# A change to a kernel

A Trainium2 kernel in Tile. Each change is traced through the code before it is run; then its result is given, and at the end why.

## The inputs

From the reference program:

~~~python
kernel_name = 'mk_conv_preact_d2_conv_nchw32_4fd965'
def setup_inputs(seed: int = 0):
    np.random.seed(seed)
    _w = jnp.asarray
    def _rec_inputs():
        import jax
        import jax.numpy as jnp
        _gk = jax.random.key(seed)
        x = -0.00033 + 1 * jax.random.normal(jax.random.fold_in(_gk, 1), (8, 32, 252, 252), jnp.float32)
        return x
    x = _rec_inputs()
    def _L0_conv_setup():
        import jax, jax.numpy as jnp
        import numpy as np
        key = jax.random.key(seed)
        k1, k2 = jax.random.split(key)
        x = jax.random.normal(k1, (8, 32, 252, 252), dtype=jnp.float32)
        weight = jax.random.normal(k2, (32, 32, 5, 5), dtype=jnp.float32)
        return {'x': x, 'weight': weight}
    _L0_conv_all = _L0_conv_setup()
    _L0_conv_in = {k: v for k, v in _L0_conv_all.items() if k in ('weight', )}
    del _L0_conv_all
    def _L1_conv_setup():
        import jax, jax.numpy as jnp
        import numpy as np
        key = jax.random.key(seed)
        k1, k2 = jax.random.split(key)
        x = jax.random.normal(k1, (8, 32, 252, 252), dtype=jnp.float32)
        weight = jax.random.normal(k2, (32, 32, 5, 5), dtype=jnp.float32)
        return {'x': x, 'weight': weight}
    _L1_conv_all = _L1_conv_setup()
    _L1_conv_in = {k: v for k, v in _L1_conv_all.items() if k in ('weight', )}
    del _L1_conv_all
    return {
        "x": x,
        "L0_conv_weight": _L0_conv_in["weight"],
        "L1_conv_weight": _L1_conv_in["weight"],
    }
~~~

## The kernel

This version passes the check below.

~~~python
from contextlib import ExitStack
import concourse.bass as bass
import concourse.tile as tile
from concourse import mybir
from concourse.masks import make_identity
from concourse._compat import with_exitstack
F32 = mybir.dt.float32
BF16 = mybir.dt.bfloat16
AF = mybir.ActivationFunctionType
ALU = mybir.AluOpType
AX = mybir.AxisListType
E = mybir.EngineType
P = 128
Q = 32
EPS = 1e-5
SLOT = 15.3
@with_exitstack
def tile_conv_preact_x2(ctx: ExitStack, tc: tile.TileContext, x: bass.AP, w0: bass.AP, w1: bass.AP, out: bass.AP):
    nc = tc.nc
    B, C, H, W = x.shape
    K = w0.shape[1]
    assert (C, K, H, W) == (32, 5, 252, 252)
    NB = H // 2
    NT = 4
    ROWS = 4 * NT
    NCH = 8
    WIN = (NB + 2, NB + 3)
    WOUT = (NB, NB + 1)
    WMAX = WIN[1]
    NPIX = NB * NB
    PIECE = 1134
    NPIECE = NPIX // PIECE
    NU = 6 * 3 * P
    const = ctx.enter_context(tc.tile_pool(name="const", bufs=1))
    xpool = ctx.enter_context(tc.tile_pool(name="xpool", bufs=2))
    spool = ctx.enter_context(tc.tile_pool(name="spool", bufs=2))
    ypool = ctx.enter_context(tc.tile_pool(name="ypool", bufs=9))
    tpool = ctx.enter_context(tc.tile_pool(name="tpool", bufs=5))
    vpool = ctx.enter_context(tc.tile_pool(name="vpool", bufs=1))
    cpool = ctx.enter_context(tc.tile_pool(name="cpool", bufs=2))
    wpool = ctx.enter_context(tc.tile_pool(name="wpool", bufs=3))
    opool = ctx.enter_context(tc.tile_pool(name="opool", bufs=2))
    small = ctx.enter_context(tc.tile_pool(name="small", bufs=2))
    dram = ctx.enter_context(tc.tile_pool(name="dram", bufs=1, space=bass.MemoryType.DRAM))
    psum = ctx.enter_context(tc.tile_pool(name="psum", bufs=4, space=bass.MemoryType.PSUM))
    V, A, G, T, S = nc.vector, nc.scalar, nc.gpsimd, nc.tensor, nc.sync
    stt = V.scalar_tensor_tensor
    table = []
    def at(t: float, fn, *args, **kw):
        table.append((t, len(table), fn, args, kw))
    def ps_tile(name: str):
        return psum.tile([P, 2, 512], F32, tag="ps", name=name)
    def quad(cp: int, rp: int) -> slice:
        q = 2 * cp + rp
        return slice(q * Q, (q + 1) * Q)
    quads = [(cp, rp) for cp in range(2) for rp in range(2)]
    halves = [slice(0, 64), slice(64, 128)]
    def runs(rows):
        got = []
        for i, r in enumerate(rows):
            if got and r == got[-1][1] + 2 * got[-1][2]:
                got[-1][2] += 1
            else:
                got.append([i, r, 1])
        return got
    def image_row(r: int) -> int:
        if r < 0:
            return -r if r == -1 else 0
        return {252: 250, 253: 249, 254: 2, 255: 3, 256: 3}.get(r, r)
    xs, xtail = {}, {}
    def load(b: int, c: int, lo: int, n: int):
        if lo == ROWS:
            xtail[b] = small.tile([P, 2, 256], F32, tag="xtail", name=f"xtail_{b}")
        elif lo == 0:
            xs[b, c] = xpool.tile([P, ROWS, 256], F32, tag="xs", name=f"xs_{b}_{c}")
        t = xtail[b] if lo == ROWS else xs[b, c][:, lo : lo + n]
        q0 = c * ROWS + lo
        for cp, rp in quads[: 2 if once(b, c) else 4]:
            rows = [image_row(2 * (q0 + i) - 3 + rp) for i in range(n)]
            for i, r, m in runs(rows):
                S.dma_start(t[quad(cp, rp), i : i + m, 1 - cp : 1 - cp + W], x[b, :, r : r + 2 * m - 1 : 2, :])
    def borders(b: int, c: int, lo: int, n: int):
        t = xtail[b] if lo == ROWS else xs[b, c][:, lo : lo + n]
        G.tensor_copy(t[0:64, :, 0:255:254], t[0:64, :, 2:251:248])
        if once(b, c):
            G.tensor_copy(t[0:64, :, 253:254], t[0:64, :, 251:252])
            G.tensor_copy(t[0:64, :, 255:256], t[0:64, :, 3:4])
        else:
            G.tensor_copy(t[64:128, :, 252:253], t[64:128, :, 250:251])
            G.tensor_copy(t[64:128, :, 254:255], t[64:128, :, 2:3])
    def even_columns(b: int, c: int, lo: int, n: int):
        t = xs[b, c][:, lo : lo + n]
        A.copy(t[64:128, :, 0:256:2], t[0:64, :, 1:256:2])
    def once(b: int, c: int) -> bool:
        return b == 0 and c < 3
    def parts(b: int, c: int):
        if b == 0 and c < 3:
            return (((0, ROWS),), ((0, 2), (2, 14)), ((0, 2), (2, 14)))[c]
        return ((0, ROWS),) + (((ROWS, 2),) if c == NCH - 1 else ())
    ident = const.tile([P, P], F32, tag="ident", name="ident")
    member = const.tile([P, C // 2], F32, tag="member", name="member")
    member2 = const.tile([P, C // 2], F32, tag="member2", name="member2")
    avg = {}
    coef = const.tile([P, 5], F32, tag="coef", name="coef")
    eye = const.tile([P, Q], F32, tag="eye", name="eye")
    resid = const.tile([P, 6, Q], F32, tag="resid", name="resid")
    def matrices():
        avg_yy = const.tile([P, 4, C // 2, 2], F32, tag="avg_yy", name="avg_yy")
        avg_sy = const.tile([P, 4, C // 2, 2], F32, tag="avg_sy", name="avg_sy")
        avg_ss = const.tile([P, C // 2, 8], F32, tag="avg_ss", name="avg_ss")
        V.tensor_reduce(member, ident.rearrange("p (g j) -> p g j", j=8), axis=AX.X, op=ALU.add)
        for q in range(4):
            for e in range(2):
                G.tensor_scalar(avg_sy[:, q, :, e], member, 1.0 / 8, None, ALU.mult)
        for j in range(8):
            G.tensor_scalar(avg_ss[:, :, j], member, 1.0 / 8, None, ALU.mult)
        V.tensor_reduce(member2, ident.rearrange("p (q g e) -> p g q e", q=4, e=2), axis=AX.XY, op=ALU.add)
        for q in range(4):
            for e in range(2):
                G.tensor_scalar(avg_yy[:, q, :, e], member2, 1.0 / 8, None, ALU.mult)
        avg["yy"] = avg_yy.rearrange("p q g e -> p (q g e)")
        avg["sy"] = avg_sy.rearrange("p q g e -> p (q g e)")
        avg["ss"] = avg_ss.rearrange("p g j -> p (g j)")
        for i, v in enumerate((1.0, -3.0, 3.0, 6.0, -1.0)):
            V.memset(coef[:, i : i + 1], v)
    GR = ((0.25, -1 / 6, -1 / 6, 1 / 24, 1 / 24, 0.0), (0.0, -1 / 6, 1 / 6, 1 / 12, -1 / 12, 0.0))
    def residual():
        V.tensor_reduce(eye, ident.rearrange("p (q o) -> p o q", o=Q), axis=AX.X, op=ALU.add)
        for cp, rp in quads:
            for k in range(6):
                G.tensor_scalar(resid[quad(cp, rp), k, :], eye[quad(cp, rp), :], GR[1 - rp][k], None, ALU.mult)
    stats, norm = {}, {}
    def begin_sums(b: int, l: int):
        n = (NPIECE, NCH)[l]
        stats[b, l] = (
            small.tile([P, 2, n], F32, tag=f"acc{l}", name=f"acc_{b}_{l}"),
            small.tile([P, 1], F32, tag=f"negk{l}", name=f"negk_{b}_{l}"),
        )
    def first_sum(b: int, l: int, i: int, n: int, src, junk, reduce: bool = False):
        if i == 0:
            begin_sums(b, l)
        acc, negk = stats[b, l]
        if reduce:
            V.tensor_reduce(acc[:, 0, i : i + 1], src, axis=AX.X, op=ALU.add)
        else:
            A.activation(junk, src, AF.Identity, accum_out=acc[:, 0, i : i + 1])
        if i == 0:
            V.tensor_scalar(negk, acc[:, 0, 0:1], -1.0 / n, None, ALU.mult)
    def second_sum(b: int, l: int, i: int, src, junk):
        acc, negk = stats[b, l]
        A.activation(junk, src, AF.Square, bias=negk, accum_out=acc[:, 1, i : i + 1])
    pieces = {}
    def load_piece(b: int, i: int):
        src = x[b].rearrange("ch h w -> (ch h w)").rearrange("(p n) -> p n", p=P)
        if b == 0:
            t = ypool.tile([P, PIECE], F32, tag="y", name=f"st_{b}_{i}")
        else:
            t = spool.tile([P, PIECE], F32, tag="st", name=f"st_{b}_{i}")
        S.dma_start(t, src[:, i * PIECE : (i + 1) * PIECE])
        pieces[b, i] = t
    def piece_sums(b: int, i: int, reduce: bool = False):
        t = pieces.pop((b, i))
        first_sum(b, 0, i, PIECE, t, t, reduce)
        second_sum(b, 0, i, t, t)
    SUMMED = (0, 3, 6, 8, 10, 12)
    OTHERS = tuple(i for i in range(NPIECE) if i not in SUMMED)
    bn = const.tile([P, 3 * len(OTHERS), 6], F32, tag="bn", name="bn")
    def first_sums(i: int):
        t = pieces[0, i]
        if i in SUMMED:
            j = SUMMED.index(i)
            junk = vpool.tile([P, PIECE], BF16, tag="junk", name=f"junk_0_{i}")
            first_sum(0, 0, j, PIECE, t, junk)
            second_sum(0, 0, j, t, junk)
        else:
            j, n = OTHERS.index(i), PIECE // 3
            for k in range(3):
                V.bn_stats(bn[:, 3 * j + k, :], t[:, k * n : (k + 1) * n])
    def summed_moments():
        n, f = len(SUMMED) * PIECE, len(SUMMED) / NPIECE
        acc, negk = stats[0, 0]
        tot = tiny("tot", 0, 0, 2)
        V.tensor_reduce(tot, acc[:, :, 0 : len(SUMMED)], axis=AX.X, op=ALU.add)
        mv = tiny("mva", 0, 0, 2)
        V.tensor_scalar(mv, tot, 1.0 / n, None, ALU.mult)
        dk = tiny("dk", 0, 0)
        V.tensor_add(dk, mv[:, 0:1], negk)
        nvar = tiny("nvara", 0, 0)
        stt(nvar, dk, dk, mv[:, 1:2], ALU.mult, ALU.subtract)
        V.tensor_scalar(nvar, nvar, f, None, ALU.mult)
        chain[0, 0] = [mv, nvar]
    def first_mean():
        f = len(OTHERS) / NPIECE
        mva, nvara = chain[0, 0]
        ba = tiny("ba", 0, 0, 2)
        V.bn_aggr(ba, bn)
        diff = tiny("diff", 0, 0)
        V.tensor_sub(diff, ba[:, 0:1], mva[:, 0:1])
        mv = tiny("mv", 0, 0, 2)
        stt(mv[:, 0:1], diff, f, mva[:, 0:1], ALU.mult, ALU.add)
        chain[0, 0] = [mv, nvara, diff, ba]
    def first_variance():
        f = len(OTHERS) / NPIECE
        mv, nvara, diff, ba, pm = chain[0, 0]
        sq = tiny("sq", 0, 0)
        stt(sq, diff, -f * (1 - f), diff, ALU.mult, ALU.mult)
        nvar = tiny("nvar", 0, 0)
        stt(nvar, ba[:, 1:2], -f, nvara, ALU.mult, ALU.add)
        V.tensor_add(nvar, nvar, sq)
        chain[0, 0] = [mv, nvar, pm]
    def root_table():
        t = tiny("std", 0, 0)
        A.activation(t, coef[:, 0:1], AF.Sqrt)
    def tiny(name: str, b: int, l: int, n: int = 1):
        return small.tile([P, n], F32, tag=name, name=f"{name}_{b}_{l}")
    chain = {}
    def moments(b: int, l: int):
        acc, negk = stats.pop((b, l))
        tot = tiny("tot", b, l, 2)
        V.tensor_reduce(tot, acc, axis=AX.X, op=ALU.add)
        mv = tiny("mv", b, l, 2)
        V.tensor_scalar(mv, tot, 1.0 / NPIX, None, ALU.mult)
        dk = tiny("dk", b, l)
        V.tensor_add(dk, mv[:, 0:1], negk)
        nvar = tiny("nvar", b, l)
        stt(nvar, dk, dk, mv[:, 1:2], ALU.mult, ALU.subtract)
        chain[b, l] = [mv, nvar]
    spare = []
    def group_mean(b: int, l: int):
        mv = chain[b, l][0]
        pm = spare[-1][:, 1, 509:511]
        T.matmul(pm[:, 0:1], avg[("ss", "yy")[l]], mv[:, 0:1], start=True, stop=True)
        if l == 0:
            T.matmul(pm[:, 1:2], avg["sy"], mv[:, 0:1], start=True, stop=True)
        chain[b, l].append(pm)
    def deviations(b: int, l: int):
        mv, nvar, pm = chain[b, l]
        n = 2 - l
        mean = tiny("mean", b, l, 2)
        V.tensor_copy(mean[:, 0:n], pm[:, 0:n])
        m = tiny(f"means{l}", b, l, 5)
        V.tensor_scalar(m, coef, mean[:, n - 1 : n], None, ALU.mult)
        dev = tiny("dev", b, l)
        V.tensor_sub(dev, mv[:, 0:1], mean[:, 0:1])
        sq = tiny("sq", b, l)
        stt(sq, dev, dev, nvar, ALU.mult, ALU.subtract)
        norm[b, l] = [None, m]
        chain[b, l] = [sq]
    def group_var(b: int, l: int):
        pv = spare[-1][:, 1, 511:512]
        T.matmul(pv, avg[("sy", "yy")[l]], chain[b, l][0], start=True, stop=True)
        chain[b, l] = [pv]
    def variance(b: int, l: int):
        var = tiny("var", b, l)
        V.tensor_scalar(var, chain[b, l][0], EPS, None, ALU.add)
        std = tiny("std", b, l)
        A.activation(std, var, AF.Sqrt)
        chain[b, l] = [var, std]
    def inverse(b: int, l: int):
        var, std = chain.pop((b, l))
        inv = tiny("inv", b, l)
        V.reciprocal(inv, std)
        fix = tiny("fix", b, l)
        V.tensor_mul(fix, inv, inv)
        V.tensor_mul(fix, fix, var)
        V.tensor_scalar(fix, fix, -0.5, 1.5, ALU.mult, ALU.add)
        rstd = tiny(f"rstd{l}", b, l)
        V.tensor_mul(rstd, inv, fix)
        norm[b, l][0] = rstd
    def finish_stats(b: int, l: int, *times):
        for t, fn in zip(times, (moments, group_mean, deviations, group_var, variance, inverse)):
            at(t, fn, b, l)
    udram, uraw, wraw, scaled = {}, {}, {}, {}
    def load_weights(l: int, eng):
        t = ypool.tile([P, K, K, C], F32, tag="y", name=f"wraw{l}")
        for q in range(4):
            eng.dma_start(t[q * Q : (q + 1) * Q], (w0, w1)[l])
        wraw[l] = t
    def fill_blocks(l: int, blocks, v):
        for cp, rp in quads:
            for cq, rq in quads:
                rr = [i for i in range(3) if 0 <= 2 * i - rp + rq < K]
                cc = [i for i in range(3) if 0 <= 2 * i - cp + cq < K]
                a, e = 2 * rr[0] - rp + rq, 2 * cc[0] - cp + cq
                n, m = len(rr), len(cc)
                to = (2 * cq + rq) * Q
                v.tensor_copy(
                    blocks[quad(cp, rp), rr[0] : rr[0] + n, cc[0] : cc[0] + m, to : to + Q],
                    wraw[l][quad(cp, rp), a : a + 2 * n - 1 : 2, e : e + 2 * m - 1 : 2, :],
                )
                yield
    def first_blocks():
        blocks = wraw["b"] = ypool.tile([P, 3, 3, P], F32, tag="y", name="blocks0")
        G.memset(blocks, 0.0)
        for _ in fill_blocks(0, blocks, G):
            pass
    def first_transform():
        blocks = wraw["b"]
        u = uraw[0] = wpool.tile([P, 6, 3, P], F32, tag="u", name="uraw0")
        g2, g1, g0 = (blocks[:, i] for i in range(3))
        A.activation(u[:, 0], g0, AF.Copy, scale=0.25)
        A.copy(u[:, 5], g2)
        t = vpool.tile([P, 2, 3, P], F32, tag="s", name="g_sums")
        V.tensor_add(t[:, 0], g0, g2)
        V.tensor_add(u[:, 1], t[:, 0], g1)
        V.tensor_sub(u[:, 2], g1, t[:, 0])
        stt(t[:, 1], g2, 4.0, g0, ALU.mult, ALU.add)
        stt(u[:, 3], g1, 2.0, t[:, 1], ALU.mult, ALU.add)
        stt(u[:, 4], g1, -2.0, t[:, 1], ALU.mult, ALU.add)
        for k, f in ((2, 1 / 6), (4, 1 / 24), (1, -1 / 6), (3, 1 / 24)):
            A.activation(u[:, k], u[:, k], AF.Copy, scale=f)
    def transform_weights(l: int, v):
        blocks = ypool.tile([P, 3, 3, P], F32, tag="y", name=f"blocks{l}")
        v.memset(blocks, 0.0)
        yield from fill_blocks(l, blocks, v)
        u = wpool.tile([P, 6, 3, P], F32, tag="u", name=f"uraw{l}")
        g2, g1, g0 = (blocks[:, i] for i in range(3))
        for fn, *args in (
            (v.tensor_scalar, u[:, 0], g0, 0.25, None, ALU.mult),
            (v.tensor_copy, u[:, 5], g2),
            (v.tensor_add, u[:, 3], g0, g2),
            (v.tensor_add, u[:, 1], u[:, 3], g1),
            (v.tensor_scalar, u[:, 1], u[:, 1], -1 / 6, None, ALU.mult),
            (v.tensor_sub, u[:, 2], g1, u[:, 3]),
            (v.tensor_scalar, u[:, 2], u[:, 2], 1 / 6, None, ALU.mult),
            (v.tensor_scalar, g2, g2, 4.0, None, ALU.mult),
            (v.tensor_add, g0, g0, g2),
            (v.tensor_scalar, g1, g1, 2.0, None, ALU.mult),
            (v.tensor_add, u[:, 3], g0, g1),
            (v.tensor_scalar, u[:, 3], u[:, 3], 1 / 24, None, ALU.mult),
            (v.tensor_sub, u[:, 4], g0, g1),
            (v.tensor_scalar, u[:, 4], u[:, 4], 1 / 24, None, ALU.mult),
        ):
            fn(*args)
            yield
        uraw[l] = u
        while True:
            yield
    def keep_weights(l: int):
        d = dram.tile([P, NU], F32, tag=f"ud{l}", name=f"ud{l}")
        A.dma_start(d, uraw[l].rearrange("p k c q -> p (k c q)"))
        udram[l] = d
    def fetch_weights(b: int, l: int):
        u = wpool.tile([P, 6, 3, P], F32, tag="u", name=f"u_{b}_{l}")
        S.dma_start(u.rearrange("p k c q -> p (k c q)"), udram[l])
        scaled[b, l] = u
    def add_residual(eng, u, ks):
        for cp, rp in quads:
            to = (2 * (1 - cp) + (1 - rp)) * Q
            dst = u[quad(cp, rp), ks, 1 + cp, to : to + Q]
            eng.tensor_add(dst, dst, resid[quad(cp, rp), ks])
    def scale_weights(b: int, l: int):
        flat = scaled[b, l].rearrange("p k c q -> p (k c q)")
        A.activation(flat, flat, AF.Copy, scale=norm[b, l][0])
    pairs = (slice(2, 5, 2), slice(1, 4, 2), slice(0, 6, 5))
    def scale_points(b: int, l: int, ks: slice):
        u, f = scaled[b, l], "p k c q -> p k (c q)"
        A.activation(u[:, ks].rearrange(f), u[:, ks].rearrange(f), AF.Copy, scale=norm[b, l][0])
    def first_weights(ks: slice):
        if (0, 0) not in scaled:
            scaled[0, 0] = wpool.tile([P, 6, 3, P], F32, tag="u", name="u_0_0")
        u, f = scaled[0, 0], "p k c q -> p k (c q)"
        dst, src = u[:, ks].rearrange(f), uraw[0][:, ks].rearrange(f)
        if ks.start == 2:
            V.tensor_scalar(dst, src, norm[0, 0][0], None, ALU.mult)
        else:
            A.activation(dst, src, AF.Copy, scale=norm[0, 0][0])
    ts = {}
    ytile, ytail = {}, {}
    def transform(t0: float, b: int, l: int, c: int, late: float = 0):
        wi = WIN[l]
        got = {}
        def differences():
            v = vpool.tile([P, ROWS, wi], F32, tag="v", name=f"v_{b}_{l}_{c}")
            u1 = vpool.tile([P, NT, wi], F32, tag="u1", name=f"u1_{b}_{l}_{c}")
            u2 = vpool.tile([P, NT, wi], F32, tag="u2", name=f"u2_{b}_{l}_{c}")
            if l == 0:
                t = xs.pop((b, c))[:, :, 0:256:2]
                nxt = (xs[b, c + 1] if c + 1 < NCH else xtail[b])[:, :, 0:256:2]
            else:
                t = ytile[b, c]
                nxt = ytile[b, c + 1] if c + 1 < NCH else ytail[b]
            V.tensor_sub(v[:, 0 : ROWS - 2], t[:, 2:ROWS], t[:, 0 : ROWS - 2])
            stt(u1, t[:, 1:ROWS:4], -4.0, t[:, 3:ROWS:4], ALU.mult, ALU.add)
            stt(u2[:, 0 : NT - 1], t[:, 2 : ROWS - 4 : 4], -4.0, t[:, 4:ROWS:4], ALU.mult, ALU.add)
            V.tensor_sub(v[:, ROWS - 2 : ROWS], nxt[:, 0:2], t[:, ROWS - 2 : ROWS])
            stt(u2[:, NT - 1], t[:, ROWS - 2], -4.0, nxt[:, 0], ALU.mult, ALU.add)
            got.update(v=v.rearrange("p (t i) w -> p t i w", i=4), u1=u1, u2=u2)
        def points24():
            t = tpool.tile([P, 2, NT, wi], F32, tag="t", name=f"t24_{b}_{l}_{c}")
            V.tensor_sub(t[:, 0], got["u2"], got["u1"])
            stt(t[:, 1], got["v"][:, :, 1], -2.0, got["v"][:, :, 2], ALU.mult, ALU.add)
            ts[b, l, c] = {0: t}
        def point3():
            t = tpool.tile([P, 2, NT, wi], F32, tag="t", name=f"t13_{b}_{l}_{c}")
            stt(t[:, 1], got["v"][:, :, 1], 2.0, got["v"][:, :, 2], ALU.mult, ALU.add)
            ts[b, l, c][1] = t
        def point1():
            stt(ts[b, l, c][1][:, 0], got["u2"], norm[b, l][1][:, 3:4], got["u1"], ALU.add, ALU.add)
        def points05():
            t = tpool.tile([P, NT, 2, wi], F32, tag="t", name=f"t05_{b}_{l}_{c}")
            stt(t, got["v"][:, :, 0:2], -4.0, got["v"][:, :, 2:4], ALU.mult, ALU.add)
            ts[b, l, c][2] = t
        for dt, fn in ((0, differences), (3.6, points24), (4.9, point3), (5.5 + late, point1), (6.2, points05)):
            at(t0 + dt, fn)
    def conv(t0: float, b: int, l: int, c: int, nth: int):
        wo = WOUT[l]
        n = NT * wo
        got = {}
        def product(k: int):
            which, e = {2: (0, 0), 4: (0, 1), 1: (1, 0), 3: (1, 1), 0: (2, 0), 5: (2, 1)}[k]
            if e == 0:
                got[which] = ps_tile(f"m{which}_{b}_{l}_{c}")
                if which == 0:
                    spare[:] = [got[which]]
            ps, u, t = got[which], scaled[b, l], ts[b, l, c][which]
            rhs = t[:, :, e] if which == 2 else t[:, e]
            dst = ps[:, e, 0:n].rearrange("p (t w) -> p t w", t=NT)
            for i in range(3):
                T.matmul(dst, u[:, k, 2 - i, :], rhs[:, :, i : i + wo], start=(i == 0), stop=(i == 2))
        def rows(a):
            return a.rearrange("p (t w) -> p t w", t=NT)
        def yrow(i: int):
            cols = slice(1, 1 + wo) if l == 0 else slice(0, wo)
            return got["y"][:, i:ROWS:4, cols]
        def evacuate(e: int):
            if e == 0:
                got["d"] = cpool.tile([P, 2, n], F32, tag="d", name=f"d_{b}_{l}_{c}")
            m = norm[b, l][1]
            A.activation(got["d"][:, e], got[0][:, e, 0:n], AF.Identity, bias=m[:, (1, 0)[e] : (2, 1)[e]])
        def sums():
            got["s"] = vpool.tile([P, 2, n], F32, tag="s", name=f"s_{b}_{l}_{c}")
            V.tensor_add(got["s"], got[1][:, :, 0:n], got["d"])
        def differences():
            V.tensor_sub(got["d"], got[1][:, :, 0:n], got["d"])
        def middle():
            s, d = got["s"], got["d"]
            got["y"] = ypool.tile([P, ROWS, (WMAX, wo)[l]], F32, tag="y", name=f"y_{b}_{l}_{c}")
            if l == 0:
                ytile[b, c] = got["y"]
            stt(yrow(1), rows(d[:, 1]), 2.0, rows(d[:, 0]), ALU.mult, ALU.add)
            stt(yrow(2), rows(s[:, 1]), 4.0, rows(s[:, 0]), ALU.mult, ALU.add)
            V.tensor_add(s[:, 0], s[:, 0], s[:, 1])
            stt(d[:, 0], d[:, 1], 8.0, d[:, 0], ALU.mult, ALU.add)
        def outer(e: int):
            src, i = ("s", "d")[e], 3 * e
            stt(yrow(i), rows(got[2][:, e, 0:n]), norm[b, l][1][:, 2 + e : 3 + e], rows(got[src][:, 0]), ALU.add, ALU.add)
        for i, k in enumerate((2, 4, 1, 3, 0, 5)):
            at(t0 + 2.55 * i, product, k)
        at(t0 + 3.5, evacuate, 0)
        at(t0 + 6.2, evacuate, 1)
        at(t0 + 10.2, sums)
        at(t0 + 11.4, differences)
        at(t0 + 12.6, middle)
        at(t0 + SLOT - (2 if (b, l, c) == order[-1] else 0), outer, 0)
        at(t0 + SLOT, outer, 1)
        (keep if l == 0 else store)(t0 + SLOT + 1.5, b, c, got)
    def keep(t0: float, b: int, c: int, got):
        lo, hi = (1 if c == 0 else 0), (ROWS - 1 if c == NCH - 1 else ROWS)
        def stat(which: int):
            src = got["y"][:, lo:hi, 1 : 1 + NB]
            if which == 0:
                got["junk"] = vpool.tile([P, ROWS, NB], BF16, tag="junk", name=f"junk_{b}_{c}")
                first_sum(b, 1, c, (hi - lo) * NB, src, got["junk"][:, lo:hi])
            else:
                second_sum(b, 1, c, src, got["junk"][:, lo:hi])
        def reflect():
            y, copy = got["y"], A.copy
            copy(y[:, :, 0:1], y[:, :, 1:2])
            copy(y[0:64, :, NB + 1 : NB + 2], y[0:64, :, NB : NB + 1])
            copy(y[64:128, :, NB + 1 : NB + 2], y[64:128, :, NB - 1 : NB])
            copy(y[:, :, NB + 2 : NB + 3], y[:, :, 2:3])
            if c == 0:
                copy(y[:, 0, :], y[:, 1, :])
                t = ytail[b] = small.tile([P, 2, WMAX], F32, tag="ytail", name=f"ytail_{b}")
                copy(t, y[:, 2:4, :])
            if c == NCH - 1:
                for cp in range(2):
                    copy(y[quad(cp, 0), ROWS - 1, :], y[quad(cp, 0), ROWS - 2, :])
                    copy(y[quad(cp, 1), ROWS - 1, :], y[quad(cp, 1), ROWS - 3, :])
        at(t0, stat, 0)
        at(t0 + 2.7, stat, 1)
        at(t0 + 5.5, reflect)
    def store_last(t0: float, got):
        def interleave(i: int, n: int, engines):
            for h in range(2):
                if i == 0:
                    got["o", h] = opool.tile([P, 4, 2 * WOUT[1]], F32, tag="o", name=f"o_last_{h}")
                for s in range(2):
                    r = 8 * h + 4 * s + i
                    for cp in range(2):
                        dst, src = got["o", h][halves[s], i : i + n, cp::2], got["y"][halves[cp], r : r + n, :]
                        eng = engines[(4 * h + 2 * s + cp) % len(engines)]
                        (eng.copy if eng is A else eng.tensor_copy)(dst, src)
        def send(i: int, n: int):
            for h in range(2):
                for s in range(2):
                    for rp in range(2):
                        r = 2 * ((NCH - 1) * ROWS + 8 * h + 4 * s + i) - 1 + rp
                        m = min(n, (H + 1 - r) // 2)
                        if m > 0:
                            q = 2 * s + rp
                            S.dma_start(
                                out[B - 1, :, r : r + 2 * m - 1 : 2, :],
                                got["o", h][q * Q : (q + 1) * Q, i : i + m, 1 : 1 + W],
                            )
        at(t0 - 2.8, interleave, 0, 3, (A,))
        at(t0 - 2.6, send, 0, 3)
        at(t0, interleave, 3, 1, (A, V))
        at(t0 + 1, send, 3, 1)
    def store(t0: float, b: int, c: int, got):
        def interleave(h: int):
            o = got["o", h] = opool.tile([P, 4, 2 * WOUT[1]], F32, tag="o", name=f"o_{b}_{c}_{h}")
            for s in range(2):
                for cp in range(2):
                    A.copy(o[halves[s], :, cp::2], got["y"][halves[cp], 8 * h + 4 * s : 8 * h + 4 * s + 4, :])
        def send(h: int):
            o = got.pop(("o", h))
            for s in range(2):
                for rp in range(2):
                    r = 2 * (c * ROWS + 8 * h + 4 * s) - 1 + rp
                    use = [i for i in range(4) if 0 <= r + 2 * i < H]
                    if not use:
                        continue
                    i, m = use[0], len(use)
                    q = 2 * s + rp
                    S.dma_start(
                        out[b, :, r + 2 * i : r + 2 * i + 2 * m - 1 : 2, :], o[q * Q : (q + 1) * Q, i : i + m, 1 : 1 + W]
                    )
        if (b, c) == (B - 1, NCH - 1):
            store_last(t0, got)
            return
        at(t0, interleave, 0)
        at(t0 + 2.7, send, 0)
        at(t0 + 5.0, interleave, 1)
        at(t0 + 7.7, send, 1)
    order = [(0, 0, c) for c in range(NCH)]
    for k in range((B - 1) * NCH):
        order += [(1 + k // NCH, 0, k % NCH), (k // NCH, 1, k % NCH)]
    order += [(B - 1, 1, c) for c in range(NCH)]
    for n in ((0, 1, 0), (B - 2, 1, NCH - 2)):
        i = order.index(n)
        order[i : i + 2] = order[i + 1], n
    inputs = [(b, c) for b in range(B) for c in range(NCH)]
    t0 = -100.0
    at(t0, load_weights, 0, A)
    at(t0, make_identity, nc, ident)
    at(t0 + 0.1, matrices)
    at(t0 + 0.2, root_table)
    for i in range(3):
        at(t0, load_piece, 0, i)
    for n, part in (((0, 0), (0, ROWS)), ((0, 1), (0, 2))):
        at(t0, load, *n, *part)
        at(t0 + 12, borders, *n, *part)
        at(t0 + 12.5, even_columns, *n, *part)
    for i in range(3, 7):
        at(t0, load_piece, 0, i)
    at(t0 + 4, first_blocks)
    for i in range(NPIECE):
        at(t0 + 5 + 1.7 * i, first_sums, i)
        if i + 7 < NPIECE:
            at(t0 + 5.1 + 1.7 * i, load_piece, 0, i + 7)
    at(t0 + 14.5, first_transform)
    at(t0 + 14, residual)
    transform(t0 + 13, *order[0], late=50)
    for n, part in (((0, 1), (2, 14)), ((0, 2), (0, 2)), ((0, 2), (2, 14))):
        at(t0 + 26, load, *n, *part)
        at(t0 + 35, borders, *n, *part)
        at(4.2 if n[1] == 2 and part[0] else t0 + 69, even_columns, *n, *part)
    at(t0 + 27, load_weights, 1, S)
    at(t0 + 29, lambda: spare.append(ps_tile("ps_first")))
    def warm():
        for _ in range(3):
            T.matmul(spare[-1][:, 0, 0:WARM], ident, ts[order[0]][0][:, 0, 0, 0:WARM], start=True, stop=True)
    WARM = 128
    at(t0 + 28.5, summed_moments)
    at(t0 + 30, first_mean)
    at(t0 + 31, group_mean, 0, 0)
    at(t0 + 31.5, first_variance)
    at(t0 + 32, deviations, 0, 0)
    at(t0 + 33, group_var, 0, 0)
    at(t0 + 34, variance, 0, 0)
    at(t0 + 35, inverse, 0, 0)
    for i, ks in enumerate((slice(2, 3), slice(4, 5), pairs[1], pairs[2])):
        at(t0 + 66 + i, first_weights, ks)
        at(t0 + 66.5 + i, lambda ks=ks: add_residual(V, scaled[0, 0], ks))
    at(1.0, keep_weights, 0)
    steps = transform_weights(1, G)
    for i in range(32):
        at(8.0 + i // 5 * SLOT, next, steps)
    at(8 * SLOT, keep_weights, 1)
    for i, (b, l, c) in enumerate(order):
        t0 = i * SLOT
        conv(t0, b, l, c, i)
        if i + 1 < len(order):
            transform(t0 + 1.6, *order[i + 1])
            nb, nl, ncx = order[i + 1]
            k = inputs.index((nb, ncx)) + 2
            if nl == 0 and 2 < k < len(inputs):
                for part in parts(*inputs[k]):
                    at(t0 + 4.0, load, *inputs[k], *part)
                    at(t0 + 15.5, borders, *inputs[k], *part)
        if l == 0 and b + 1 < B:
            wide = 1 if b == 0 else 2
            if c == 0:
                at(t0 + 1.0, load_piece, b + 1, 0)
                at(t0 + 1.0, load_piece, b + 1, 1)
            if c < NPIECE // 2:
                for j in range(2):
                    p = 2 * c + j
                    t = t0 + (j * SLOT if wide == 2 else 2.7 * j) + 9.0
                    at(t, piece_sums, b + 1, p)
                    if p + 2 < NPIECE:
                        at(t + 2.6, load_piece, b + 1, p + 2)
            if c == 2:
                at(t0 + 14, fetch_weights, b + 1, 0)
            if c == NCH - 1:
                finish_stats(b + 1, 0, *(t0 + t for t in (1.55, 5.05, 5.15, 7.6, 7.65, 7.7)))
                for j, ks in enumerate(pairs):
                    at(t0 + (10.5, 11.5, 16.9)[j], scale_points, b + 1, 0, ks)
                    at(t0 + (11.3, 16.9, 20)[j], lambda b=b, ks=ks: add_residual(G, scaled[b + 1, 0], ks))
        if l == 0 and c == NCH - 1:
            t0 += SLOT
            at(t0 + 0.3, fetch_weights, b, 1)
            finish_stats(b, 1, *(t0 + t for t in (9.9, 12.7, SLOT + 1.55, SLOT + 5.05, SLOT + 5.15, SLOT + 6.45)))
            for j, ks in enumerate(pairs):
                at(t0 + SLOT + (8.8, 8.9, 12.5)[j], scale_points, b, 1, ks)
                at(t0 + SLOT + (9.8, 11.5, 13.5)[j], lambda b=b, ks=ks: add_residual(G, scaled[b, 1], ks))
    with tc.manual_schedule(engines={E.PE, E.DVE, E.Activation, E.Pool, E.SP}):
        for _, _, fn, args, kw in sorted(table, key=lambda e: e[:2]):
            fn(*args, **kw)
_OUTS = [((8, 32, 252, 252), "float32")]
def kernel(**inputs):
    import numpy as _np
    import concourse.bacc as _bacc
    import concourse.tile as _tile
    from concourse import mybir as _mybir
    from concourse.bass_utils import run_bass_kernel_spmd as _run
    laid = {
        "x": _np.ascontiguousarray(inputs["x"]),
        "L0_conv_weight": _np.ascontiguousarray(_np.transpose(inputs["L0_conv_weight"], (1, 2, 3, 0))),
        "L1_conv_weight": _np.ascontiguousarray(_np.transpose(inputs["L1_conv_weight"], (1, 2, 3, 0))),
    }
    nc = _bacc.Bacc("TRN2", target_bir_lowering=False, num_devices=1)
    arrays, args = {}, []
    for name, a in laid.items():
        arrays[f"in_{name}_dram"] = a
        args.append(nc.dram_tensor(f"in_{name}_dram", a.shape, _mybir.dt.from_np(a.dtype), kind="ExternalInput").ap())
    for i, (shape, dtype) in enumerate(_OUTS):
        dt = _mybir.dt.from_np(_np.dtype(dtype))
        args.append(nc.dram_tensor(f"out_{i}_dram", shape, dt, kind="ExternalOutput").ap())
    with _tile.TileContext(nc) as tc:
        tile_conv_preact_x2(tc, *args)
    r = _run(nc, [arrays], core_ids=[0])
    got = tuple(r.results[0][f"out_{i}_dram"] for i in range(len(_OUTS)))
    return got[0]
~~~

## The check

Each version is built for the chip and then run in the instruction-level simulator with its race detector on. The run must end, and the outputs must be finite and agree with the reference within bounds. A version can fail by a data race, a semaphore race, a deadlock, NaN or inf, wrong values, a read of memory that it has not written, or a refusal by the build. The simulator fills memory that was never written with NaN and refuses most reads of bytes that still belong to an earlier tile. Tile gives a tile its slot at its first write; tiles of one tag take their slots in the order in which the code first writes them, while other ready work may be reordered; a deadlock over slots is found when the kernel is built. The race detector takes semaphore waits and drains, with what follows from them, as order. Queue order serves between TensorE's matmuls and transposes, except in the row-tile case below; on another engine it does not order a compute instruction's write after an earlier compute instruction's read, whatever the distance. It also counts as data races, when nothing orders them, two engines on one PSUM bank and 32-partition quadrant, reads included; two matmuls from different row tiles of one tiling mode into one bank and quadrant; and two Pool instructions in which different Q7 cores both read or both write the same 16 partitions, the cores being counted from each operand's start partition. A wait on an engine's compute instruction covers its earlier compute instructions. Most reads of SBUF or PSUM bytes last written under another tensor's name are refused, padding included.

## Change 1, to the kernel above

~~~diff
--- before.py
+++ after.py
@@ -95,7 +95,7 @@
         return b == 0 and c < 3
     def parts(b: int, c: int):
         if b == 0 and c < 3:
-            return (((0, ROWS),), ((0, 2), (2, 14)), ((0, 2), (2, 14)))[c]
+            return (((0, 10), (10, 6)), ((0, 2), (2, 14)), ((0, 2), (2, 14)))[c]
         return ((0, ROWS),) + (((ROWS, 2),) if c == NCH - 1 else ())
     ident = const.tile([P, P], F32, tag="ident", name="ident")
     member = const.tile([P, C // 2], F32, tag="member", name="member")
@@ -125,10 +125,13 @@
             V.memset(coef[:, i : i + 1], v)
     GR = ((0.25, -1 / 6, -1 / 6, 1 / 24, 1 / 24, 0.0), (0.0, -1 / 6, 1 / 6, 1 / 12, -1 / 12, 0.0))
     def residual():
-        V.tensor_reduce(eye, ident.rearrange("p (q o) -> p o q", o=Q), axis=AX.X, op=ALU.add)
+        gr = const.tile([P, 6], F32, tag="gr", name="gr")
         for cp, rp in quads:
             for k in range(6):
-                G.tensor_scalar(resid[quad(cp, rp), k, :], eye[quad(cp, rp), :], GR[1 - rp][k], None, ALU.mult)
+                G.memset(gr[quad(cp, rp), k : k + 1], GR[1 - rp][k])
+        V.tensor_reduce(eye, ident.rearrange("p (q o) -> p o q", o=Q), axis=AX.X, op=ALU.add)
+        for k in range(6):
+            V.tensor_scalar(resid[:, k, :], eye, gr[:, k : k + 1], None, ALU.mult)
     stats, norm = {}, {}
     def begin_sums(b: int, l: int):
         n = (NPIECE, NCH)[l]
@@ -165,6 +168,7 @@
     SUMMED = (0, 3, 6, 8, 10, 12)
     OTHERS = tuple(i for i in range(NPIECE) if i not in SUMMED)
     bn = const.tile([P, 3 * len(OTHERS), 6], F32, tag="bn", name="bn")
+    bn_sums = const.tile([P, 6], F32, tag="bn_sums", name="bn_sums")
     def first_sums(i: int):
         t = pieces[0, i]
         if i in SUMMED:
@@ -181,20 +185,20 @@
         acc, negk = stats[0, 0]
         tot = tiny("tot", 0, 0, 2)
         V.tensor_reduce(tot, acc[:, :, 0 : len(SUMMED)], axis=AX.X, op=ALU.add)
-        mv = tiny("mva", 0, 0, 2)
+        mv = bn_sums[:, 0:2]
         V.tensor_scalar(mv, tot, 1.0 / n, None, ALU.mult)
         dk = tiny("dk", 0, 0)
         V.tensor_add(dk, mv[:, 0:1], negk)
-        nvar = tiny("nvara", 0, 0)
+        nvar = bn_sums[:, 2:3]
         stt(nvar, dk, dk, mv[:, 1:2], ALU.mult, ALU.subtract)
         V.tensor_scalar(nvar, nvar, f, None, ALU.mult)
         chain[0, 0] = [mv, nvar]
     def first_mean():
         f = len(OTHERS) / NPIECE
         mva, nvara = chain[0, 0]
-        ba = tiny("ba", 0, 0, 2)
+        ba = bn_sums[:, 3:5]
         V.bn_aggr(ba, bn)
-        diff = tiny("diff", 0, 0)
+        diff = bn_sums[:, 5:6]
         V.tensor_sub(diff, ba[:, 0:1], mva[:, 0:1])
         mv = tiny("mv", 0, 0, 2)
         stt(mv[:, 0:1], diff, f, mva[:, 0:1], ALU.mult, ALU.add)
@@ -361,63 +365,81 @@
             scaled[0, 0] = wpool.tile([P, 6, 3, P], F32, tag="u", name="u_0_0")
         u, f = scaled[0, 0], "p k c q -> p k (c q)"
         dst, src = u[:, ks].rearrange(f), uraw[0][:, ks].rearrange(f)
-        if ks.start == 2:
-            V.tensor_scalar(dst, src, norm[0, 0][0], None, ALU.mult)
-        else:
-            A.activation(dst, src, AF.Copy, scale=norm[0, 0][0])
+        A.activation(dst, src, AF.Copy, scale=norm[0, 0][0])
     ts = {}
     ytile, ytail = {}, {}
-    def transform(t0: float, b: int, l: int, c: int, late: float = 0):
+    def transform(t0: float, b: int, l: int, c: int):
         wi = WIN[l]
         got = {}
-        def differences():
-            v = vpool.tile([P, ROWS, wi], F32, tag="v", name=f"v_{b}_{l}_{c}")
-            u1 = vpool.tile([P, NT, wi], F32, tag="u1", name=f"u1_{b}_{l}_{c}")
-            u2 = vpool.tile([P, NT, wi], F32, tag="u2", name=f"u2_{b}_{l}_{c}")
+        def source():
             if l == 0:
-                t = xs.pop((b, c))[:, :, 0:256:2]
-                nxt = (xs[b, c + 1] if c + 1 < NCH else xtail[b])[:, :, 0:256:2]
-            else:
-                t = ytile[b, c]
-                nxt = ytile[b, c + 1] if c + 1 < NCH else ytail[b]
-            V.tensor_sub(v[:, 0 : ROWS - 2], t[:, 2:ROWS], t[:, 0 : ROWS - 2])
-            stt(u1, t[:, 1:ROWS:4], -4.0, t[:, 3:ROWS:4], ALU.mult, ALU.add)
-            stt(u2[:, 0 : NT - 1], t[:, 2 : ROWS - 4 : 4], -4.0, t[:, 4:ROWS:4], ALU.mult, ALU.add)
-            V.tensor_sub(v[:, ROWS - 2 : ROWS], nxt[:, 0:2], t[:, ROWS - 2 : ROWS])
-            stt(u2[:, NT - 1], t[:, ROWS - 2], -4.0, nxt[:, 0], ALU.mult, ALU.add)
-            got.update(v=v.rearrange("p (t i) w -> p t i w", i=4), u1=u1, u2=u2)
-        def points24():
-            t = tpool.tile([P, 2, NT, wi], F32, tag="t", name=f"t24_{b}_{l}_{c}")
-            V.tensor_sub(t[:, 0], got["u2"], got["u1"])
-            stt(t[:, 1], got["v"][:, :, 1], -2.0, got["v"][:, :, 2], ALU.mult, ALU.add)
-            ts[b, l, c] = {0: t}
+                nxt = xs[b, c + 1] if c + 1 < NCH else xtail[b]
+                return xs[b, c][:, :, 0:256:2], nxt[:, :, 0:256:2]
+            return ytile[b, c], ytile[b, c + 1] if c + 1 < NCH else ytail[b]
+        def row_pairs(j0: int = 0, j1: int = NT):
+            if j0 == 0:
+                got["v"] = vpool.tile([P, ROWS, wi], F32, tag="v", name=f"v_{b}_{l}_{c}")
+            v, (t, nxt) = got["v"], source()
+            r0, r1 = 4 * j0, min(4 * j1, ROWS - 2)
+            V.tensor_sub(v[:, r0:r1], t[:, r0 + 2 : r1 + 2], t[:, r0:r1])
+            if j1 == NT:
+                V.tensor_sub(v[:, r1:ROWS], nxt[:, 0:2], t[:, r1:ROWS])
+            got["vt"] = v.rearrange("p (t i) w -> p t i w", i=4)
+        def row_quads(j0: int = 0, j1: int = NT):
+            if j0 == 0:
+                got["u1"] = vpool.tile([P, NT, wi], F32, tag="u1", name=f"u1_{b}_{l}_{c}")
+                got["u2"] = vpool.tile([P, NT, wi], F32, tag="u2", name=f"u2_{b}_{l}_{c}")
+            u1, u2, (t, nxt) = got["u1"], got["u2"], source()
+            r0, k1 = 4 * j0, min(j1, NT - 1)
+            stt(u1[:, j0:j1], t[:, r0 + 1 : 4 * j1 : 4], -4.0, t[:, r0 + 3 : 4 * j1 : 4], ALU.mult, ALU.add)
+            stt(u2[:, j0:k1], t[:, r0 + 2 : 4 * k1 : 4], -4.0, t[:, r0 + 4 : 4 * k1 + 1 : 4], ALU.mult, ALU.add)
+            if j1 == NT:
+                stt(u2[:, k1], t[:, ROWS - 2], -4.0, nxt[:, 0], ALU.mult, ALU.add)
+        def point2(j0: int = 0, j1: int = NT):
+            if j0 == 0:
+                t = tpool.tile([P, 2, NT, wi], F32, tag="t", name=f"t24_{b}_{l}_{c}")
+                ts[b, l, c] = {0: t}
+            V.tensor_sub(ts[b, l, c][0][:, 0, j0:j1], got["u2"][:, j0:j1], got["u1"][:, j0:j1])
+        def point4(j0: int = 0, j1: int = NT):
+            vt = got["vt"][:, j0:j1]
+            stt(ts[b, l, c][0][:, 1, j0:j1], vt[:, :, 1], -2.0, vt[:, :, 2], ALU.mult, ALU.add)
         def point3():
-            t = tpool.tile([P, 2, NT, wi], F32, tag="t", name=f"t13_{b}_{l}_{c}")
-            stt(t[:, 1], got["v"][:, :, 1], 2.0, got["v"][:, :, 2], ALU.mult, ALU.add)
-            ts[b, l, c][1] = t
+            if (b, l, c) != order[0]:
+                ts[b, l, c][1] = tpool.tile([P, 2, NT, wi], F32, tag="t", name=f"t13_{b}_{l}_{c}")
+            stt(ts[b, l, c][1][:, 1], got["vt"][:, :, 1], 2.0, got["vt"][:, :, 2], ALU.mult, ALU.add)
         def point1():
+            if (b, l, c) == order[0]:
+                ts[b, l, c][1] = tpool.tile([P, 2, NT, wi], F32, tag="t", name=f"t13_{b}_{l}_{c}")
             stt(ts[b, l, c][1][:, 0], got["u2"], norm[b, l][1][:, 3:4], got["u1"], ALU.add, ALU.add)
         def points05():
             t = tpool.tile([P, NT, 2, wi], F32, tag="t", name=f"t05_{b}_{l}_{c}")
-            stt(t, got["v"][:, :, 0:2], -4.0, got["v"][:, :, 2:4], ALU.mult, ALU.add)
+            stt(t, got["vt"][:, :, 0:2], -4.0, got["vt"][:, :, 2:4], ALU.mult, ALU.add)
             ts[b, l, c][2] = t
-        for dt, fn in ((0, differences), (3.6, points24), (4.9, point3), (5.5 + late, point1), (6.2, points05)):
-            at(t0 + dt, fn)
+        if (b, l, c) == order[0]:
+            for j in (0, 2):
+                for fn in (row_quads, point2, row_pairs, point4):
+                    at(t0 + j / 10, fn, j, j + 2)
+            at(t0 + 4.9, point1)
+            at(t0 + 5.5, point3)
+        else:
+            for dt, fn in ((0, row_pairs), (2, row_quads), (3.6, point2), (4.2, point4), (4.9, point3), (5.5, point1)):
+                at(t0 + dt, fn)
+        at(t0 + 6.2, points05)
     def conv(t0: float, b: int, l: int, c: int, nth: int):
         wo = WOUT[l]
         n = NT * wo
         got = {}
-        def product(k: int):
+        def product(k: int, j0: int = 0, j1: int = NT):
             which, e = {2: (0, 0), 4: (0, 1), 1: (1, 0), 3: (1, 1), 0: (2, 0), 5: (2, 1)}[k]
-            if e == 0:
+            if e == 0 and j0 == 0:
                 got[which] = ps_tile(f"m{which}_{b}_{l}_{c}")
                 if which == 0:
                     spare[:] = [got[which]]
             ps, u, t = got[which], scaled[b, l], ts[b, l, c][which]
             rhs = t[:, :, e] if which == 2 else t[:, e]
-            dst = ps[:, e, 0:n].rearrange("p (t w) -> p t w", t=NT)
+            dst = ps[:, e, 0:n].rearrange("p (t w) -> p t w", t=NT)[:, j0:j1]
             for i in range(3):
-                T.matmul(dst, u[:, k, 2 - i, :], rhs[:, :, i : i + wo], start=(i == 0), stop=(i == 2))
+                T.matmul(dst, u[:, k, 2 - i, :], rhs[:, j0:j1, i : i + wo], start=(i == 0), stop=(i == 2))
         def rows(a):
             return a.rearrange("p (t w) -> p t w", t=NT)
         def yrow(i: int):
@@ -446,7 +468,11 @@
             src, i = ("s", "d")[e], 3 * e
             stt(yrow(i), rows(got[2][:, e, 0:n]), norm[b, l][1][:, 2 + e : 3 + e], rows(got[src][:, 0]), ALU.add, ALU.add)
         for i, k in enumerate((2, 4, 1, 3, 0, 5)):
-            at(t0 + 2.55 * i, product, k)
+            if (b, l, c) == order[0] and i < 2:
+                for j in (0, 2):
+                    at(t0 + 1.3 * i + 2.55 * j / 2, product, k, j, j + 2)
+            else:
+                at(t0 + 2.55 * i, product, k)
         at(t0 + 3.5, evacuate, 0)
         at(t0 + 6.2, evacuate, 1)
         at(t0 + 10.2, sums)
@@ -547,43 +573,41 @@
     at(t0, make_identity, nc, ident)
     at(t0 + 0.1, matrices)
     at(t0 + 0.2, root_table)
-    for i in range(3):
-        at(t0, load_piece, 0, i)
-    for n, part in (((0, 0), (0, ROWS)), ((0, 1), (0, 2))):
-        at(t0, load, *n, *part)
-        at(t0 + 12, borders, *n, *part)
-        at(t0 + 12.5, even_columns, *n, *part)
-    for i in range(3, 7):
+    for i in range(7):
         at(t0, load_piece, 0, i)
     at(t0 + 4, first_blocks)
     for i in range(NPIECE):
-        at(t0 + 5 + 1.7 * i, first_sums, i)
+        at(t0 + 5 + 1.5 * i, first_sums, i)
         if i + 7 < NPIECE:
-            at(t0 + 5.1 + 1.7 * i, load_piece, 0, i + 7)
-    at(t0 + 14.5, first_transform)
-    at(t0 + 14, residual)
-    transform(t0 + 13, *order[0], late=50)
-    for n, part in (((0, 1), (2, 14)), ((0, 2), (0, 2)), ((0, 2), (2, 14))):
-        at(t0 + 26, load, *n, *part)
-        at(t0 + 35, borders, *n, *part)
-        at(4.2 if n[1] == 2 and part[0] else t0 + 69, even_columns, *n, *part)
-    at(t0 + 27, load_weights, 1, S)
-    at(t0 + 29, lambda: spare.append(ps_tile("ps_first")))
-    def warm():
-        for _ in range(3):
-            T.matmul(spare[-1][:, 0, 0:WARM], ident, ts[order[0]][0][:, 0, 0, 0:WARM], start=True, stop=True)
-    WARM = 128
+            at(t0 + 5.1 + 1.5 * i, load_piece, 0, i + 7)
+    at(t0 + 14, first_transform)
+    at(t0 + 18, residual)
+    head = [(inputs[i], part) for i in range(3) for part in parts(*inputs[i])]
+    for i, (n, part) in enumerate(head):
+        at(t0 + 26 + i / 10, load, *n, *part)
+        at(t0 + (29.5, 32, 32, 36, 37, 75)[i], borders, *n, *part)
+        at(t0 + (30.2, 68.5, 68.6, 71.5, 71.6, 100 + 4.2)[i], even_columns, *n, *part)
+        if i == 3:
+            at(t0 + 26 + i / 10, load_weights, 1, S)
+    def warm(n: int, src):
+        for _ in range(n):
+            T.matmul(spare[-1][:, 0, 0:P], ident, src[:, 0:P], start=True, stop=True)
+    at(t0 + 26, lambda: spare.append(ps_tile("ps_first")))
+    at(t0 + 26, lambda: warm(9, pieces[0, 12]))
     at(t0 + 28.5, summed_moments)
-    at(t0 + 30, first_mean)
-    at(t0 + 31, group_mean, 0, 0)
-    at(t0 + 31.5, first_variance)
-    at(t0 + 32, deviations, 0, 0)
-    at(t0 + 33, group_var, 0, 0)
-    at(t0 + 34, variance, 0, 0)
-    at(t0 + 35, inverse, 0, 0)
+    at(t0 + 29, first_mean)
+    at(t0 + 29.5, group_mean, 0, 0)
+    at(t0 + 30, first_variance)
+    at(t0 + 30, warm, 2, ident)
+    at(t0 + 30.5, deviations, 0, 0)
+    at(t0 + 31.5, group_var, 0, 0)
+    at(t0 + 32, warm, 8, ident)
+    at(t0 + 32.5, variance, 0, 0)
+    at(t0 + 33.5, inverse, 0, 0)
+    transform(t0 + 64, *order[0])
     for i, ks in enumerate((slice(2, 3), slice(4, 5), pairs[1], pairs[2])):
-        at(t0 + 66 + i, first_weights, ks)
-        at(t0 + 66.5 + i, lambda ks=ks: add_residual(V, scaled[0, 0], ks))
+        at(t0 + (68, 68.1, 70, 70.5)[i], first_weights, ks)
+        at(t0 + 70.5 + i, lambda ks=ks: add_residual(G, scaled[0, 0], ks))
     at(1.0, keep_weights, 0)
     steps = transform_weights(1, G)
     for i in range(32):
~~~

### Trace

1. The hunks in order, without judgement.
 - `parts`: chunk (0,0) becomes `((0, 10), (10, 6))`, tag `xs` rows 0:10 and 10:16.
 - `residual`: new const tile `gr` [128,6] written by Pool memsets; `resid` now written by `V.tensor_scalar`.
 - New const tile `bn_sums` [128,6] replaces the small tags mva, nvara, ba and diff.
 - `first_weights`: all on ScalarE.
 - `transform`: split into `row_pairs`, `row_quads`, `point2`, `point4`, with a two-part form for `order[0]` on tags v, u1, u2, t; `xs.pop` is gone.
 - `product`: takes j0, j1; the first two points of the first conv are split over PSUM tag `ps`.
 - Prologue: new times for loads, borders, even_columns, sums, warm matmuls and the statistics; `add_residual` for (0,0) moves to Pool.

2. `gr` and `resid`. Four quads times six memsets at partition starts 0, 32, 64, 96 fill all of `gr[128,6]` with `GR[1 - rp][k]`. `V.tensor_scalar(resid[:, k, :], eye, gr[:, k : k + 1], ...)` reads it afterwards in code order, as a [P,1] fp32 scalar, which the Trainium skill's VectorE page allows. Same numbers as before, in all six k.

3. `bn_sums`. Columns 0:2 are mean and second moment, 2:3 nvara, 3:5 the `bn_aggr` output, 5:6 diff. All six are disjoint. `first_variance` unpacks `mv, nvara, diff, ba, pm`: `first_mean` leaves four entries at 29, `group_mean` appends the fifth at 29.5, and `first_variance` runs at 30. Times agree.

4. Warm matmuls. `spare.append` is at t0+26 and is registered before the lambda reading `pieces[0, 12]`. `first_sums` does not pop, so the key exists; piece 12 was requested at 5.1+7.5 and wraw1 asks for a slot only at 26.3, later in code. Warm writes bank e=0, columns 0:128; the statistics sit in bank e=1, columns 509:512. VectorE reads bank e=1 while TensorE may write bank e=0: different banks, so no collision.

5. Slots of `xs`, two of them. First writes: xs_0_0 at 26.0, xs_0_1 at 26.2, xs_0_2 at 26.4. Can the third hang? It needs xs_0_0 released, hence the VectorE reads at 64 and a ScalarE copy at 68.5. Those need SP loads at 26.0 to 26.2, all ahead of 26.4 on SP, and Pool borders at 29.5 and 32, ahead of the Pool border at 37 that waits on xs_0_2. `load_weights(1)` at 26.3 is ahead too, and wants a y slot from an already summed piece. ScalarE touches xs_0_2 only at 71.6. No cycle is seen.

6. Row ranges of the split transform. For j0=0, j1=2: u1 takes rows 1,5 and 3,7; u2 takes 2,6 and 4,8 (`r0 + 4 : 4 * k1 + 1 : 4` is 4:9:4); v[0:8] takes rows 2:10 minus 0:8. Highest row is 9, inside the first part (0,10). For j0=2, j1=4: u1 takes rows 9,13 and 11,15; u2 takes row 10 and row 12, then row 14 with `nxt[:, 0]`; v[8:14] takes 10:16 minus 8:14, v[14:16] takes nxt rows 0:2. Shapes match for the slices (u1 2 rows, u2 1 plus 1).

7. Who writes those rows, on all 128 partitions? For (0,0), `once` is true, so `quads[: 2 ...]` loads only partitions 0:64. `borders` writes only `t[0:64]`. Partitions 64:128 come solely from `A.copy(t[64:128, :, 0:256:2], t[0:64, :, 1:256:2])` in `even_columns`.

8. Times of that copy against the reads. The six head entries are (0,0)(0,10); (0,0)(10,6); (0,1)(0,2); (0,1)(2,14); (0,2)(0,2); (0,2)(2,14). `even_columns` gets (30.2, 68.5, 68.6, 71.5, 71.6, 104.2). So rows 0:10 are copied at t0+30.2, rows 10:16 at t0+68.5, and xs_0_1 rows 0:2 at t0+68.6. The transform is `transform(t0 + 64, *order[0])`, and inside it `at(t0 + j / 10, fn, j, j + 2)` with j in (0, 2): times 64.0 and 64.2. `order[0]` is (0,0,0), since the swap acts on (0,1,0) and (6,1,6) only.

9. Does the sort restore the order? The table is sorted by `e[:2]`, time and then index; 64.2 comes before 68.5 whatever the index. Thus `row_quads(2, 4)` is traced before the copy of rows 10:16. Its first op reads `t[:, 9:16:4]` and `t[:, 11:16:4]`, rows 13, 11 and 15 among them, on partitions 64:128. No instruction has written those bytes; the later ScalarE copy becomes a write after a read and is made to wait for the read. The old code had copy at 12.5 and reads at 13.

10. Could the engines run the copy first anyway? Dependencies follow traced order, and the block is a `manual_schedule` over DVE and Activation. The traced read has no edge to that copy except the one that holds the copy back. The same holds for `nxt[:, 0]` and `nxt[:, 0:2]`: xs_0_1 partitions 64:128 are unwritten at 64.2. Two reads are affected, in three ops of the j=2 part.

11. Remaining places. `product` halves: k=2 at 0 and 2.55 go to bank e=0, k=4 at 1.3 and 3.85 to bank e=1. Each half finishes its three-matmul group before the next `start=True` in that bank, so the clearing of written bits described by the Trainium skill's PSUM page harms nothing. `point1` at 68.9 creates t13 for the first chunk, `point3` at 69.5 fills the other half. `first_weights` at 68, 68.1, 70, 70.5 precede each Pool `add_residual` at 70.5 to 73.5; the tie at 70.5 is settled by index, and it concerns different k. `resid` is complete from 18. Pool adds read SBUF only.

12. Weighing. Statistics, slots, PSUM and residual close. The finding of steps 8 to 10 is fixed by constants, so it holds on every schedule: VectorE's `row_quads(2, 4)` meets unwritten bytes of xs_0_0 before any output exists. NaN in u1 and v would follow, but the read of never-written memory comes first. Forecast: failure by an uninitialised read.

Verdict before the run: it reads memory that it has not written, or goes out of bounds (chance of passing: 3 in 100).

### Result

The version read memory that it had not written, or went out of bounds.

~~~text
RuntimeError: Attempt to read data for sbuf tensor xs_0_0_282 (id: 45) accessed memory that's partially uninitialized
~~~

## Trying a fix

Steps 6 to 10 found this. `xs_0_0_282` in the message is the `xs_0_0` tile: `row_quads(2, 4)` at 64.2 reads its rows 11, 13 and 15 on partitions 64:128, before `even_columns` fills rows 10:16 at 68.5 and `xs_0_1` rows 0:2 at 68.6.

~~~diff
--- before.py
+++ after.py
@@ -419,5 +419,5 @@
             for j in (0, 2):
                 for fn in (row_quads, point2, row_pairs, point4):
-                    at(t0 + j / 10, fn, j, j + 2)
+                    at(t0 + 2.4 * j, fn, j, j + 2)
             at(t0 + 4.9, point1)
             at(t0 + 5.5, point3)
~~~

The second part now stands at 68.8, after both copies (68.5, 68.6) and before `point1` at 68.9; the first part stays at 64 and needs only rows 0:10. No tile or byte is added. The slot of `xs_0_0` still frees ahead of Pool's border at 37, because neither VectorE's reads nor the copies wait on that border. A fault hidden by the early stop, in the split matmuls or new statistics, is the main risk, and recounting shows none. Chance of passing: 88 in 100.

The patched version passed the check.

The run confirms that tracing the second part at 68.8 gives every read of the first transform written bytes; the patched version was not run on a chip. The patch cures the fault. On VectorE no other instruction is traced between the two parts, so its order there is unchanged. The second part now waits for both copies, which stand on ScalarE behind `first_weights` at 68 and 68.1. The other place to mend is the `even_columns` times 68.5 and 68.6, which could move ahead of 64.2.

## Why change 1 failed

The deciding rule, that a read takes its data only from writes traced before it, comes from the code and the check's result. In the earlier passing kernel one copy covered all 16 rows of the first chunk at t0+12.5, and the copy of the next chunk's rows 0:2 had the same time, both before the reads at t0+13. The result would be wrong on a chip too (not run): the later copy is held behind the read, so stale bytes enter the first conv's transform.

The trace in hindsight. The forecast before the run was right. Steps 7 to 9 decided it. Step 10 miscounts: "Two reads are affected, in three ops of the j=2 part". All five source-reading ops there meet unwritten rows: the u1 op, both u2 ops and both v subtractions. Two of the five also read `nxt`. The gap on xs_0_1 was not reached in the failing run; the patched version closes it too, because its second part at 68.8 follows the copy at 68.6.

To carry over. When a tile's load is split into row parts and its reader is moved in a time-sorted table, list for every partition range the last writer of each part, and compare its time with the first read of those rows, the neighbouring tile's rows included.
